# A change to a kernel

A Trainium2 kernel in raw Bass. Each change is traced through the code before it is run; then its result is given, and at the end why.

## The inputs

From the reference program:

~~~python
kernel_name = 'mk_flamingo_gated_d2_seqx_r8_5139f5'
~~~

The reference program's inputs, by name, type and shape:

~~~text
x: float32 [4, 256, 256]
ctx_1024: float32 [4, 256, 128]
g_xattn: float32 [2]
g_ffn: float32 [2]
L0_xattn_Wq: float32 [128, 128]
L0_xattn_bq: float32 [128]
L0_xattn_Wk: float32 [128, 128]
L0_xattn_bk: float32 [128]
L0_ffn_gate_weight: float32 [32, 256]
L0_ffn_gate_up_proj: float32 [32, 192, 256]
L0_ffn_down_proj: float32 [32, 256, 96]
L1_xattn_Wq: float32 [256, 2048]
L1_xattn_Wk: float32 [128, 2048]
L1_xattn_Wv: float32 [128, 2048]
L1_xattn_Wo: float32 [2048, 256]
L1_xattn_gq: float32 [128]
L1_xattn_gk: float32 [128]
L1_ffn_gate_w: float32 [704, 256]
L1_ffn_up_w: float32 [704, 256]
L1_ffn_down_w: float32 [256, 704]
L1_ffn_gate_s: float32 [704]
L1_ffn_up_s: float32 [704]
L1_ffn_down_s: float32 [256]
~~~

## The kernel

This version passes the check below. Parts that the changes do not touch are left out, as marked.

~~~python
from contextlib import ExitStack
import concourse.bass as bass
from concourse import mybir
P = 128
BATCH, SEQ, DIM, CDIM = 4, 256, 256, 128
TOK = BATCH * SEQ
TILES = TOK // P
HALF = 512
HTILES = HALF // P
KT = DIM // P
OT_ = DIM // P
EXPERTS, TOPK, INTER = 32, 8, 96
THRESHOLD = 0.8
GROUP = 4
GROUPS = EXPERTS // GROUP
PARTS = INTER // 32
MW = 3 * DIM
HEADS, HD = 16, 128
FF = 704
FFT = FF // P
FFR = FF - FFT * P
EPS = 1e-5
# ... lines 23 to 26 left out
ALU = mybir.AluOpType
ACT = mybir.ActivationFunctionType
AX = mybir.AxisListType
BQ, BK, GQ, GK, DS, GS = 0, 1, 2, 3, 4, 6
US = GS + FFT
TAIL = US + FFT
NCOLS = TAIL + 1
class Signal:
    def __init__(self, sem):
        self.sem, self.n = sem, 0
    def on(self, ins, by=1):
        ins.then_inc(self.sem, by)
        self.n += by
        return self.n
def flamingo(nc, x_d, ctxn_d, ctxT_d, w0_d, cols_d, tailg_d, tailu_d, gates_d, gw_d, moe_d,
             wq_d, wk_d, wv_d, wo_d, wff_d, w2t_d, out_d, comb_d):
    ctx = ExitStack()
    with ctx:
        base = (nc.sbuf_base + 31) // 32 * 32
        top = [0]
        def place(name, shape, dt=F32, at=None):
            size = 4 if dt != BF16 else 2
            for s in shape[1:]:
                size *= s
            size = (size + 31) // 32 * 32
            off = top[0] if at is None else at
            if at is None:
                top[0] += size
            ends[name] = off + size
            assert base + off + size <= nc.sbuf_usable_end, (name, off + size)
            return nc.alloc_sbuf_tensor_at(name, list(shape), dt, offset=base + off)
        ends = {}
        def sem(name):
            return ctx.enter_context(nc.semaphore(name))
        bank = [ctx.enter_context(nc.psum_tensor(f"bank{i}", [P, 512], F32)) for i in range(8)]
        x = place("x", [P, TILES, DIM])
        lnat = top[0]
        xln = place("xln", [P, TILES, DIM])
        OT = [place(f"OT{h}", [P, OT_, HALF], at=lnat + h * 4096) for h in range(2)]
# ... lines 66 to 69 left out
        kraw = place("kraw", [P, TILES, HEADS * HD])
# ... lines 71 to 85 left out
        kst = place("kst", [P, 4])
        kss = place("kss", [P, TILES, HEADS])
# ... lines 88 to 94 left out
        zeros = place("zeros", [P, 512], BF16)
        R = top[0]
# ... lines 97 to 99 left out
        A = place("A", [P, TILES, SEQ], at=phat + 16384)
        AT = place("AT", [P, BATCH, 2, SEQ], at=phat + 24576)
# ... lines 102 to 123 left out
        r8 = place("r8", [P, TILES], at=o + 4128)
        combT = place("combT", [EXPERTS, TOK], at=o + 4608)
        CE = place("CE", [P, GROUPS, TOK], at=phat)
        whi = [place(f"whi{t}", [P, MW], F32R, at=R + 3072 * t) for t in range(PARTS)]
        wlo = [place(f"wlo{t}", [P, MW], F32R, at=R + 9216 + 3072 * t) for t in range(PARTS)]
        act = [place(f"act{h}", [P, HALF], at=R + 18432 + 2048 * h) for h in range(2)]
        hid = [place(f"hid{h}", [P, HALF], at=R + 22528 + 2048 * h) for h in range(2)]
        hidhi = [place(f"hidhi{h}", [P, HALF], F32R, at=R + 26624 + 2048 * h) for h in range(2)]
        hidlo = [place(f"hidlo{h}", [P, HALF], F32R, at=R + 30720 + 2048 * h) for h in range(2)]
        ksq = place("ksq", [P, 4 * HD], at=R + 34816)
        wraw = [place(f"wraw{t}", [P, MW], at=R + 37888 + 3072 * t) for t in range(PARTS)]
        wv = place("wv", [P, HEADS, CDIM], at=R + 47104)
        wo = place("wo", [P, HEADS, DIM], at=R + 55296)
        a3 = [R]
        def put3(name, shape, dt=F32):
            t = place(name, shape, dt, at=a3[0])
            a3[0] = ends[name]
            return t
        ctxhi = put3("ctxhi", [P, TILES, CDIM], F32R)
# ... lines 143 to 166 left out
        WFT = 2 * FFT + 1 + FFT
# ... lines 168 to 172 left out
        S = {}
        def signal(name):
            if name not in S:
                S[name] = Signal(sem(name))
            return S[name]
        NIT = GROUPS * PARTS
        ld_small, ld_ctxT, ld_x, ld_ctxn, ld_k, ld_gw, ld_v, ld_ff = [
            sem(n) for n in ("ld_small", "ld_ctxT", "ld_x", "ld_ctxn", "ld_k", "ld_gw", "ld_v", "ld_ff")]
        const = sem("const")
# ... lines 182 to 186 left out
        xt_tr = sem("xt_tr"); xt_hi = sem("xt_hi"); xt_lo = sem("xt_lo"); x_new = sem("x_new")
        ot_a = sem("ot_a"); ot_v = sem("ot_v"); ot_tr = sem("ot_tr")
        vch = sem("vch")
# ... lines 190 to 194 left out
        w_ld = [sem(f"w_ld{t}") for t in range(PARTS)]
        w_hi = sem("w_hi"); w_lo = sem("w_lo")
        g_mm = sem("g_mm"); u_mm = sem("u_mm"); silu = sem("silu"); weighted = sem("weighted")
        h_ok = sem("h_ok"); h_hi = sem("h_hi"); h_lo = sem("h_lo"); down = sem("down")
        sq_ok = sem("sq_ok"); sq_raw = sem("sq_raw"); sq_sum = sem("sq_sum"); rk_ok = sem("rk_ok")
# ... lines 200 to 209 left out
        def f32(ap):
            return ap.bitcast(F32)
        def three(mm, out, wh_, wl_, mhi, mlo, start, stop):
            mm(out, wl_, mhi, start=start, stop=False, skip_group_check=True)
            mm(out, wh_, mhi, start=False, stop=False, skip_group_check=True)
            return mm(out, wh_, mlo, start=False, stop=stop, skip_group_check=True)
        def apart(engine, sem_, value):
            engine.wait_ge(sem_, value)
        def tile_cols(i, n=P):
            return slice(i * n, (i + 1) * n)
        LAST = 2 * HEADS - 1
        def all_heads(engine, step):
            for h in range(2):
                for N in ((0, 1), (HEADS, HEADS + 1))[h]:
                    step(N % HEADS, h, N % 2, N)
                with engine.Fori(1, HEADS // 2 - 2) as pair:
                    for par in range(2):
                        step(2 * pair + par, h, par, None)
                for N in range(h * HEADS + HEADS - 4, (h + 1) * HEADS):
                    step(N % HEADS, h, N % 2, N)
        def ahead(n, h, d):
            N = n + h * HEADS + d
            return (N % HEADS, N // HEADS, N) if isinstance(n, int) else (n + d, h, N)
        BACK = {HEADS - 4: (1, 0), HEADS - 3: (1, 1), 2 * HEADS - 4: (2, 0), 2 * HEADS - 3: (2, 1)}
        TURN = {HEADS - 2: (3, 0), HEADS - 1: (3, 1), 2 * HEADS - 2: (4, 0), 2 * HEADS - 1: (4, 1)}
        PIECE = 384
        HPB = (4, 5, 6, 7, 4, 5, 7, 7)
        block = ctx.enter_context(nc.Block())
        @block.sync
        def _(sp):
# ... lines 240 to 249 left out
            def load_expert_tile(m, t, first):
                if not first:
                    apart(sp, ld_x, 16)
                    sp.wait_ge(w_lo, (m - 1) * PARTS + t + 1)
                sp.dma_start(wraw[t][:], moe_d[bass.ts(m * PARTS + t, P), :]).then_inc(w_ld[t], 16)
# ... lines 255 to 258 left out
            sp.wait_ge(combT_out, 2)
            sp.dma_start(comb_d, combT[:]).then_inc(comb_st, 16)
            sp.wait_ge(comb_st, 16)
            for m in range(GROUPS):
# ... lines 263 to 267 left out
            def load_wq(n, N):
                if not (isinstance(N, int) and N == 0):
                    apart(sp, ld_x, 16)
                    sp.wait_ge(wq_s, N)
                sp.dma_start(wqraw[:], wq_d[:, bass.ts(n, KT * HD)]).then_inc(wq_ld, 16)
            def load_ph(n, N):
                if not (isinstance(N, int) and N == 0):
                    apart(sp, ld_x, 16)
                    sp.wait_ge(omm, N)
                for dst, src in ((phhi, PHhi), (phlo, PHlo)):
                    sp.dma_start(f32(dst[:]), f32(src[:].rearrange("p h o -> p (h o)")[:, bass.ts(n, DIM)])).then_inc(ph_ld, 16)
            def head_loads(n, h, par, at):
                n2, _, N2 = ahead(n, h, 2)
                if not isinstance(N2, int) or N2 <= LAST:
                    load_wq(n2, N2)
                if at == 0:
                    sp.wait_ge(p_lo, 4)
                load_ph(n, n + h * HEADS)
                if at == 1:
                    sp.wait_ge(p_lo, 8)
                    sp.dma_start(wff[:, 0:WFT, :].rearrange("p a b -> p (a b)"), wff_d).then_inc(ld_ff, 16)
                    sp.dma_start(wff[FFR:2 * FFR, WFT, :], w2t_d).then_inc(ld_ff, 16)
            sp.wait_ge(down, 2 * NIT)
            load_wq(0, 0)
            load_wq(1, 1)
            all_heads(sp, head_loads)
            for i in range(4):
                sp.wait_ge(x_new, 4 * 3 + i + 1)
                sp.dma_start(out_d.rearrange("(t p) d -> p t d", p=P)[:, 2 * i:2 * i + 2, :],
                             x[:, 2 * i:2 * i + 2, :]).then_inc(st_out, 16)
            sp.wait_ge(st_out, 64)
        @block.gpsimd
        def _(pool):
            nc.gpsimd.memset(ident[:], 0.0).then_inc(pch, 1)
            nc.gpsimd.memset(mhalf[:], -0.5).then_inc(const, 1)
            nc.gpsimd.memset(ones[:], 1.0).then_inc(const, 1)
            pool.wait_ge(pch, 1)
            nc.gpsimd.affine_select(out=ident[:], in_=ident[:], compare_op=ALU.not_equal, fill=1.0, base=0,
                                    pattern=[[-1, P]], channel_multiplier=1).then_inc(const, 1)
            pool.wait_ge(csp_a, 1)
            nc.gpsimd.tensor_tensor(ctxTlo[:], ctxT[:], f32(ctxThi[:]), ALU.subtract).then_inc(csp_p, 1)
            pool.wait_ge(csp_a, 2)
            nc.gpsimd.tensor_tensor(wklo[:], wk[:], f32(wkhi[:]), ALU.subtract).then_inc(csp_p, 1)
            ch = [1]
            def rstd_of(group):
                k, tt = group
                pool.wait_ge(ln_var, k + 1)
                nc.gpsimd.tensor_scalar(veps[:, tt:tt + 2], mv[:, tt:tt + 2, 1], EPS, 1.0, ALU.add, ALU.mult).then_inc(pch, 1)
                ch[0] += 1
                pool.wait_ge(pch, ch[0])
                nc.gpsimd.tensor_tensor(rstd[:, tt:tt + 2], veps[:, tt:tt + 2], mhalf[:, 0:2], ALU.pow).then_inc(ln_rstd, 1)
            for b in range(BATCH):
                rstd_of((b, 2 * b))
            for b in range(BATCH):
                rstd_of((4 + b, 2 * b))
            def hidden_low(n2, h):
                pool.wait_ge(h_hi, n2 + 1)
                nc.gpsimd.tensor_tensor(hidlo[h][:], hid[h][:], f32(hidhi[h][:]), ALU.subtract).then_inc(h_lo, 1)
            def split_low(it, t):
                pool.wait_ge(w_hi, it + 1)
                nc.gpsimd.tensor_tensor(wlo[t][:], wraw[t][:], f32(whi[t][:]), ALU.subtract).then_inc(w_lo, 1)
            def key_scale(m, c):
                nc.gpsimd.tensor_tensor(rk[:, bass.ds(m, 1), c * 4:(c + 1) * 4].rearrange("p a b -> p (a b)"),
                                        kss[:, bass.ds(m, 1), c * 4:(c + 1) * 4].rearrange("p a b -> p (a b)"),
                                        mhalf[:, 0:4], ALU.pow).then_inc(rk_ok, 1)
            def moe_pool(m, first=False, last=False):
                for t in range(PARTS):
                    it = m * PARTS + t
                    if not (first and t == 0):
                        hidden_low(it * 2 - 1, 1)
                    hidden_low(it * 2, 0)
                    if not (last and t > 0):
                        split_low(it + 2, (t + 2) % PARTS)
                    for c in ([t] if t < PARTS - 1 else [t, t + 1]):
                        if not (first and t == 0):
                            pool.wait_ge(sq_sum, m * 4 + c)
                        kv = kraw[:, bass.ds(m, 1), c * 512:(c + 1) * 512].rearrange("p a b -> p (a b)")
                        nc.gpsimd.tensor_tensor(ksq[:], kv, kv, ALU.mult).then_inc(sq_ok, 1)
                        if c > 0:
                            key_scale(m, c - 1)
                        elif not first:
                            key_scale(m - 1, 3)
            for t in range(2):
                split_low(t, t)
            pool.wait_ge(k_out, 32)
            moe_pool(0, first=True)
            with pool.Fori(1, GROUPS - 1) as m:
                moe_pool(m)
            moe_pool(GROUPS - 1, last=True)
            hidden_low(2 * NIT - 1, 1)
            pool.wait_ge(sq_sum, 4 * TILES)
            key_scale(TILES - 1, 3)
            for b in range(2):
                rstd_of((8 + b, 2 * b))
            pool.wait_ge(csp, 1)
            nc.gpsimd.tensor_tensor(ctxlo[:], ctxn[:], f32(ctxhi[:]), ALU.subtract).then_inc(csp, 1)
            def norm_keys(n, H, N):
                nc.gpsimd.tensor_tensor(
                    kn[:], kraw[:, H * HTILES:(H + 1) * HTILES, bass.ts(n, HD)],
                    rk[:, H * HTILES:(H + 1) * HTILES, bass.ds(n, 1)].broadcast_to([P, HTILES, HD]),
                    ALU.mult).then_inc(kn_ok, 1)
            def query_scale(N, par):
                pool.wait_ge(q_ssout, N + 1)
                nc.gpsimd.tensor_tensor(qsc[par][:], qss[:], mhalf[:, 0:HTILES], ALU.pow).then_inc(q_sc, 1)
            def softmax_norm(N, par, b):
                pool.wait_ge(s_rec, 2 * N + b + 1)
                pm = Pm[par][:, b]
                nc.gpsimd.tensor_tensor(pm, pm, prec[par][:, b, :].unsqueeze(2).broadcast_to([P, 2, SEQ]),
                                        ALU.mult).then_inc(s_norm, 1)
            def query_weights_low(N):
                pool.wait_ge(wq_h, N + 1)
                nc.gpsimd.tensor_tensor(wqlo[:].rearrange("p a b -> p (a b)"), wqraw[:],
                                        f32(wqhi[:].rearrange("p a b -> p (a b)")), ALU.subtract).then_inc(wq_s, 1)
            def head_pool(n, h, par, at):
                N = n + h * HEADS
                if at is None or at + 2 <= LAST:
                    pool.wait_ge(kt_tr, N + 2)
                    norm_keys(*ahead(n, h, 2))
                softmax_norm(N, par, 0)
# ... lines 387 to 390 left out
                if h == 1 and at is None:
                    pool.wait_ge(ff_hi, n - 1)
                    flat = "p a b -> p (a b)"
                    c = bass.ts(n - 2, PIECE)
                    nc.gpsimd.tensor_tensor(wflo[:].rearrange(flat)[:, c], wff[:].rearrange(flat)[:, c],
                                            f32(wfhi[:].rearrange(flat)[:, c]), ALU.subtract).then_inc(ff_lo, 1)
                if at == 2 * HEADS - 4:
                    pool.wait_ge(ff_hi, 12)
                    nc.gpsimd.tensor_tensor(wflo2[:, 0, :], wff[:, WFT - 1, :], f32(wfhi[:, WFT - 1, :]),
                                            ALU.subtract).then_inc(ff_lo, 1)
                    pool.wait_ge(ff_lo, 11)
                    r = slice(FFR, 2 * FFR)
# ... lines 403 to 413 left out
            query_scale(0, 0)
            pool.wait_ge(kt_tr, 1)
            norm_keys(1, 0, 1)
            all_heads(pool, head_pool)
# ... lines 418 to 420 left out
        def _(s):
            act_ = nc.scalar.activation
            s.wait_ge(ld_ctxT, 32)
            act_(ctxThi[:], ctxT[:], ACT.Copy).then_inc(csp_a, 1)
            s.wait_ge(ld_small, 64)
            for h in range(2):
                s.wait_ge(proj, h + 1)
                act_(q0[:, tile_cols(h, HALF)], bank[h][:], ACT.Identity, bias=cols[:, BQ:BQ + 1]).then_inc(q0_out, 1)
            act_(tg[:], gates[:], ACT.Tanh).then_inc(tgr, 1)
            for b in range(BATCH):
                s.wait_ge(a_max, b + 1)
# ... lines 432 to 435 left out
                if b == 0:
                    s.wait_ge(ld_k, 16)
                    act_(wkhi[:], wk[:], ACT.Copy).then_inc(csp_a, 1)
            for b in range(BATCH):
                s.wait_ge(at_tr, b + 1)
                act_(AT[:, b].rearrange("p a b -> p (a b)"), bank[b][:], ACT.Copy).then_inc(at_out, 1)
            def key_chunk(ck):
                for tt in range(TILES):
                    s.wait_ge(kmm, ck * TILES + tt + 1)
                    act_(kraw[:, tt, bass.ts(ck, 512)], bank[4 + tt % 4][:], ACT.Copy).then_inc(k_out, 1)
            def xt_high(k, banks, half, kts=range(KT)):
                for kt in kts:
                    s.wait_ge(xt_tr, 2 * k + kt + 1)
                    act_(XThi[:, kt, tile_cols(half, HALF)], bank[banks[kt]][:], ACT.Copy).then_inc(xt_hi, 1)
            with s.Fori(0, 2) as ck:
                key_chunk(ck)
            xt_high(0, (0, 1), 0)
            xt_high(1, (2, 3), 1)
            s.wait_ge(lg_sub, 1)
            act_(lg[:], lg[:], ACT.Exp).then_inc(lg_exp, 1)
            with s.Fori(2, 4) as ck:
                key_chunk(ck)
            def moe_act(m, first=False):
                for t in range(PARTS):
                    for h in range(2):
                        n2 = (m * PARTS + t) * 2 + h
                        s.wait_ge(g_mm, n2 + 1)
                        if not (first and t == 0):
                            s.wait_ge(h_ok, n2 - 1)
                        act_(act[h][:], bank[4 + 2 * h][:], ACT.Silu).then_inc(silu, 1)
                        if first and t == 0 and h == 1:
                            for hh in range(2):
                                s.wait_ge(comb_tr, hh + 1)
                                act_(combT[:, tile_cols(hh, HALF)], bank[1 + hh][0:EXPERTS, :], ACT.Copy).then_inc(combT_out, 1)
                        if not (first and t == 0 and h == 0):
                            split_hidden(n2 - 1, 1 - h, first and n2 <= 2)
            def split_hidden(n2, h, first):
                s.wait_ge(h_ok, n2 + 1)
                if not first:
                    s.wait_ge(down, n2 - 1)
                act_(hidhi[h][:], hid[h][:], ACT.Copy).then_inc(h_hi, 1)
            moe_act(0, first=True)
            with s.Fori(1, GROUPS) as m:
                moe_act(m)
            split_hidden(2 * NIT - 1, 1, False)
            def block_end(k, acc, scale):
                act_(OT[k % 2][:, 0, :], bank[acc][:], ACT.Copy, scale=scale).then_inc(ot_a, 1)
            for h in range(2):
                s.wait_ge(down, 2 * NIT - 1 + h)
                block_end(h, h, tg[:, 1:2])
            def head_product_high(j):
                s.wait_ge(pmm, j + 1)
                act_(PHhi[:, 2 * j:2 * j + 2, :].rearrange("p a b -> p (a b)"), bank[HPB[j]][:], ACT.Copy).then_inc(p_hi, 1)
            for j in range(4):
                head_product_high(j)
            act_(ctxhi[:], ctxn[:], ACT.Copy).then_inc(csp, 1)
            xt_high(2, (0, 2), 0)
            def keys_high(N):
                s.wait_ge(kt_tr, N + 1)
                act_(khi[:], bank[3][:], ACT.Copy, scale=gain[:, 0:1]).then_inc(k_hi, 1)
            def query_high(N):
                s.wait_ge(q_mm, N + 1)
                act_(qhi[:], bank[2][:], ACT.Copy).then_inc(q_hi, 1)
                act_(qsq[:], bank[2][:], ACT.Square).then_inc(q_sq, 1)
            def softmax_exp(N, par, b, first):
                s.wait_ge(s_bias, 2 * N + b + 1)
                if not first:
                    s.wait_ge(pt_tr, 2 * N - 3 + b)
                for i in range(2):
                    act_(Pm[par][:, b, i, :], bank[4 + b][:, tile_cols(i, SEQ)], ACT.Exp, bias=nbias[:, b, i:i + 1],
                         scale=qsc[par][:, 2 * b + i:2 * b + i + 1], accum_out=psumr[:, b, i:i + 1]).then_inc(s_exp, 1)
            def probs_high(N, b):
                s.wait_ge(pt_tr, 2 * N + b + 1)
                act_(PThi[:, b].rearrange("p a b -> p (a b)"), bank[6 + b][:], ACT.Copy).then_inc(pt_hi, 1)
            def out_high(N):
                s.wait_ge(av, N + 1)
                act_(ohi[:], bank[3][:], ACT.Copy).then_inc(o_hi, 1)
            def head_act(n, h, par, at):
                N = n + h * HEADS
# ... lines 515 to 545 left out
            def ff_act(H, i):
                k = H * (FFT + 1) + i
                G, U = 4 + 2 * (i % 2), 5 + 2 * (i % 2)
                s.wait_ge(f_g, k + 1)
                if k >= 2:
                    s.wait_ge(f_h, k - 1)
                if i < FFT:
                    act_(act[i % 2][:], bank[G][:], ACT.Silu, scale=cols[:, GS + i:GS + i + 1]).then_inc(f_silu, 1)
                else:
                    act_(act[i % 2][FFR:2 * FFR, :], bank[G][0:FFR, :], ACT.Silu,
                         scale=cols[0:FFR, TAIL:NCOLS]).then_inc(f_silu, 1)
            def ff_high(H, i):
                k = H * (FFT + 1) + i
                s.wait_ge(f_h, k + 1)
                if k >= 2:
                    s.wait_ge(f_down, k - 1)
                r = slice(0, P) if i < FFT else slice(FFR, 2 * FFR)
                act_(hidhi[i % 2][r, :], hid[i % 2][r, :], ACT.Copy).then_inc(f_hi, 1)
# ... lines 564 to 574 left out
        def _(v):
            V = nc.vector
            ch = [0]
            def step(ins):
                ins.then_inc(vch, 1)
                ch[0] += 1
            def settle():
                v.wait_ge(vch, ch[0])
            lnk = [0]
            def ln_stats(tt):
                for t in (tt, tt + 1):
                    step(V.bn_stats(stats[:, t, :], x[:, t, :]))
                settle()
                V.bn_aggr(mv[:, tt, :], stats[:, tt, :]).then_inc(vch, 1)
                V.bn_aggr(mv[:, tt + 1, :], stats[:, tt + 1, :]).then_inc(ln_var, 1)
                ch[0] += 1
                settle()
            def ln_apply(k, tt):
                v.wait_ge(ln_rstd, k + 1)
                for t in (tt, tt + 1):
                    V.tensor_scalar(xln[:, t, :], x[:, t, :], mv[:, t, 0:1], rstd[:, t:t + 1],
                                    ALU.subtract, ALU.mult).then_inc(ln_out, 1)
            def xt_low(k, banks, half, kts=range(KT)):
                for kt in kts:
                    v.wait_ge(xt_hi, 2 * k + kt + 1)
                    c = tile_cols(half, HALF)
                    V.tensor_tensor(XTlo[:, kt, c], bank[banks[kt]][:], f32(XThi[:, kt, c]), ALU.subtract).then_inc(xt_lo, 1)
# ... lines 602 to 645 left out
            def bc(ap, shape):
                return ap.unsqueeze(2).broadcast_to(shape)
# ... lines 648 to 699 left out
            step(V.tensor_tensor(rw8[:], rw8[:], bc(r8[:], E8), ALU.mult))
            settle()
            full = [P, TILES, EXPERTS, TOPK]
            step(V.tensor_tensor(eq[:], idxf[:].unsqueeze(2).broadcast_to(full),
                                 iota32[:].unsqueeze(1).unsqueeze(3).broadcast_to(full), ALU.is_equal))
            settle()
            step(V.tensor_tensor(eq[:], eq[:], rw8[:].unsqueeze(2).broadcast_to(full), ALU.mult))
            settle()
            V.tensor_reduce(comb[:], eq[:], AX.X, ALU.add).then_inc(comb_ok, 1)
            def split_high(it, t, m, free):
                v.wait_ge(w_ld[t], 16 * (m + 1))
                if free:
                    v.wait_ge(down, it * 2 - 4)
                V.tensor_copy(whi[t][:], wraw[t][:]).then_inc(w_hi, 1)
            def hidden(m, n2, h, first):
                v.wait_ge(silu, n2 + 1)
                V.tensor_tensor(act[h][:], act[h][:], CE[:, bass.ds(m, 1), tile_cols(h, HALF)].rearrange("p a b -> p (a b)"),
                                ALU.mult).then_inc(weighted, 1)
                v.wait_ge(u_mm, n2 + 1)
                v.wait_ge(weighted, n2 + 1)
                if not first:
                    v.wait_ge(h_lo, n2 - 1)
                V.tensor_tensor(hid[h][:], bank[5 + 2 * h][:], act[h][:], ALU.mult).then_inc(h_ok, 1)
            def moe_vec(m, first=False, last=False):
                for t in range(PARTS):
                    it = m * PARTS + t
                    for h in range(2):
                        hidden(m, it * 2 + h, h, first and t == 0)
                    if not (last and t > 0):
                        nx = t + 2
                        split_high(it + 2, nx % PARTS, m + nx // PARTS, not (first and t == 0))
                    for c in ([t] if t < PARTS - 1 else [t, t + 1]):
                        v.wait_ge(sq_ok, m * 4 + c + 1)
                        V.tensor_reduce(kst[:], ksq[:].rearrange("p (h d) -> p h d", d=HD),
                                        AX.X, ALU.add).then_inc(sq_raw, 1)
                        v.wait_ge(sq_raw, m * 4 + c + 1)
                        V.tensor_scalar(kss[:, bass.ds(m, 1), c * 4:(c + 1) * 4].rearrange("p a b -> p (a b)"), kst[:],
                                        HD * EPS, None, ALU.add).then_inc(sq_sum, 1)
            v.wait_ge(kmm, 32)
            v.wait_ge(csp_p, 2)
            step(V.memset(zeros[:].bitcast(F32), 0.0))
            settle()
            for t in range(2):
                split_high(t, t, 0, False)
            v.wait_ge(ce_ld, 16 * GROUPS)
            moe_vec(0, first=True)
            with v.Fori(1, GROUPS - 1) as m:
                moe_vec(m)
            moe_vec(GROUPS - 1, last=True)
            def block_end(k, acc, scale):
                V.tensor_scalar(OT[k % 2][:, 1, :], bank[acc][:], scale, None, ALU.mult).then_inc(ot_v, 1)
            def residual(k, i, b):
                tt = (k % 2) * HTILES + 2 * i
                v.wait_ge(ot_tr, 2 * k + i + 1)
                xb = x[:, tt:tt + 2, :].rearrange("p a b -> p (a b)")
                V.tensor_tensor(xb, bank[b][:], xb, ALU.add).then_inc(x_new, 1)
                if k < 4:
                    v.wait_ge(x_new, 4 + 2 * k + i + 1)
                    ln_stats(tt)
            def ln_half(k):
                for i in range(2):
                    ln_apply(2 * k + 4 + i, (k % 2) * HTILES + 2 * i)
            for h in range(2):
                v.wait_ge(down, 2 * NIT - 1 + h)
                block_end(h, 2 + h, tg[:, 1:2])
            def head_product_low(j):
                v.wait_ge(p_hi, j + 1)
                ph = PHhi[:, 2 * j:2 * j + 2, :].rearrange("p a b -> p (a b)")
                pl = PHlo[:, 2 * j:2 * j + 2, :].rearrange("p a b -> p (a b)")
                V.tensor_tensor(pl, bank[HPB[j]][:], f32(ph), ALU.subtract).then_inc(p_lo, 1)
            def query_weights_high(N, ld):
                v.wait_ge(wq_ld, ld)
                if not (isinstance(N, int) and N == 0):
                    v.wait_ge(q_mm, N)
                w = wqhi[:].rearrange("p a b -> p (a b)")
                V.tensor_copy(w, wqraw[:]).then_inc(wq_h, 1)
            def keys_low(N):
                v.wait_ge(k_hi, N + 1)
                V.scalar_tensor_tensor(out=klo[:], in0=bank[3][:], scalar=gain[:, 0:1], in1=f32(khi[:]),
                                       op0=ALU.mult, op1=ALU.subtract).then_inc(k_lo, 1)
            def query_low(N):
                v.wait_ge(q_sq, N + 1)
                V.tensor_tensor(qlo[:], bank[2][:], f32(qhi[:]), ALU.subtract).then_inc(q_lo, 1)
            def query_squares(N):
                v.wait_ge(q_ss, N + 1)
                V.tensor_scalar(qss[:], bank[6][:, 0:HTILES], HD * EPS, None, ALU.add).then_inc(q_ssout, 1)
            def softmax_bias(N, par, b):
                v.wait_ge(s_mm, 2 * N + b + 1)
                V.tensor_reduce(smax[:, b, :], bank[4 + b][:].rearrange("p (i m) -> p i m", i=2), AX.X,
                                ALU.max).then_inc(s_max, 1)
                v.wait_ge(s_max, 2 * N + b + 1)
                v.wait_ge(q_sc, N + 1)
                V.scalar_tensor_tensor(out=nbias[:, b, :], in0=smax[:, b, :], scalar=-1.0, in1=qsc[par][:, 2 * b:2 * b + 2],
                                       op0=ALU.mult, op1=ALU.mult).then_inc(s_bias, 1)
            def softmax_recip(N, par, b):
                v.wait_ge(s_exp, 4 * N + 2 * b + 2)
                V.reciprocal(prec[par][:, b, :], psumr[:, b, :]).then_inc(s_rec, 1)
            def probs_low(N, b):
                v.wait_ge(pt_hi, 2 * N + b + 1)
                V.tensor_tensor(PTlo[:, b].rearrange("p a b -> p (a b)"), bank[6 + b][:],
                                f32(PThi[:, b].rearrange("p a b -> p (a b)")), ALU.subtract).then_inc(pt_lo, 1)
            def out_low(N):
                v.wait_ge(o_hi, N + 1)
                V.tensor_tensor(olo[:], bank[3][:], f32(ohi[:]), ALU.subtract).then_inc(o_lo, 1)
            flat = "p a b -> p (a b)"
            def head_vec(n, h, par, at):
                N = n + h * HEADS
# ... lines 807 to 863 left out
            def ff_vec(H, i):
                k = H * (FFT + 1) + i
                G, U = 4 + 2 * (i % 2), 5 + 2 * (i % 2)
# ... lines 867 to 871 left out
                if i < FFT:
                    V.scalar_tensor_tensor(out=hid[i % 2][:], in0=bank[U][:], scalar=cols[:, US + i:US + i + 1],
                                           in1=act[i % 2][:], op0=ALU.mult, op1=ALU.mult).then_inc(f_h, 1)
                else:
                    r = slice(FFR, 2 * FFR)
                    V.scalar_tensor_tensor(out=hid[i % 2][r, :], in0=bank[G][r, :], scalar=cols[r, TAIL:NCOLS],
                                           in1=act[i % 2][r, :], op0=ALU.mult, op1=ALU.mult).then_inc(f_h, 1)
                v.wait_ge(f_hi, k + 1)
                r = slice(0, P) if i < FFT else slice(FFR, 2 * FFR)
                V.tensor_tensor(hidlo[i % 2][r, :], hid[i % 2][r, :], f32(hidhi[i % 2][r, :]), ALU.subtract).then_inc(f_lo, 1)
            for k in range(2 * (FFT + 1)):
                ff_vec(k // (FFT + 1), k % (FFT + 1))
# ... lines 884 to 901 left out
        def _(pe):
            mm, tr = nc.tensor.matmul, nc.tensor.transpose
            pe.wait_ge(ld_ctxT, 32)
            for j in range(4):
                mm(bank[j][:], w0[:, tile_cols(j // 2)], ctxT[:, tile_cols(j % 2, HALF)],
                   start=True, stop=True).then_inc(proj, 1)
            for b in range(BATCH):
                pe.wait_ge(q0_out, b // 2 + 1)
                pe.wait_ge(k0_out, b // 2 + 1)
                for i in range(2):
                    ins = mm(bank[4 + b][:, tile_cols(i, SEQ)], q0[:, tile_cols(2 * b + i)], k0[:, tile_cols(b, SEQ)],
                             start=True, stop=True)
                ins.then_inc(energy, 1)
            pe.wait_ge(const, 3)
            for b in range(BATCH):
                pe.wait_ge(ln_out, 2 * b + 2)
                pe.wait_ge(a_exp, 2 * b + 2)
                for j in range(2):
                    for i in range(2):
                        ins = tr(bank[4 + b][:, j * SEQ + i * P:j * SEQ + (i + 1) * P], xln[:, 2 * b + i, tile_cols(j)], ident[:])
                ins.then_inc(xt0_tr, 1)
                pe.wait_ge(a_norm, 2 * b + 2)
                for j in range(2):
# ... lines 925 to 927 left out
            for b in range(BATCH):
# ... lines 929 to 934 left out
                ins.then_inc(mix, 1)
            def key_chunk(ck, first=False):
                for tt in range(TILES):
                    if not (first and tt < 4):
                        pe.wait_ge(k_out, ck * TILES + tt - 3)
                    c = tile_cols(tt)
                    three(mm, bank[4 + tt % 4][:], ctxThi[:, c], ctxTlo[:, c], wkhi[:, bass.ts(ck, 512)],
                          wklo[:, bass.ts(ck, 512)], True, True).then_inc(kmm, 1)
            def xt_transpose(k, banks, half, kts=range(KT)):
                pe.wait_ge(ln_out, 8 + 4 * k + 4)
                for kt in kts:
                    for i in range(HTILES):
                        ins = tr(bank[banks[kt]][:, tile_cols(i)], xln[:, half * HTILES + i, tile_cols(kt)], ident[:])
                    ins.then_inc(xt_tr, 1)
            pe.wait_ge(csp_p, 2)
            key_chunk(0, first=True)
            key_chunk(1)
# ... lines 952 to 956 left out
            for tt in range(TILES):
                pe.wait_ge(xt_lo, 2 if tt < HTILES else 4)
                for kt in range(KT):
                    ins = three(mm, bank[0][:, tile_cols(tt, EXPERTS)], XThi[:, kt, tile_cols(tt)], XTlo[:, kt, tile_cols(tt)],
# ... lines 961 to 977 left out
            def down_half(it, t, h, last):
                n2 = it * 2 + h
                pe.wait_ge(h_lo, n2 + 1)
                for o in range(OT_):
                    w = slice(2 * DIM + o * P, 2 * DIM + (o + 1) * P)
                    ins = three(mm, bank[2 * o + h][:], whi[t][:, w], wlo[t][:, w], hidhi[h][:], hidlo[h][:], False, last)
                ins.then_inc(down, 1)
# ... lines 985 to 995 left out
            def moe_pe(m, last=False):
                for t in range(PARTS):
                    it = m * PARTS + t
                    end = last and t == PARTS - 1
                    for h in range(2):
                        if not end:
                            gate_up(it + 1, (t + 1) % PARTS, h, False)
                        down_half(it, t, h, end)
# ... lines 1004 to 1006 left out
            def block_back(k, i, b):
                pe.wait_ge(ot_a, k + 1)
                pe.wait_ge(ot_v, k + 1)
                for j in range(2):
                    for o in range(OT_):
                        ins = tr(bank[b][:, j * DIM + o * P:j * DIM + (o + 1) * P],
                                 OT[k % 2][:, o, tile_cols(2 * i + j)], ident[:])
                ins.then_inc(ot_tr, 1)
            def head_product(j):
                for i in range(2):
                    ins = mm(bank[HPB[j]][:, tile_cols(i, DIM)], wv[:, 2 * j + i, :], wo[:, 2 * j + i, :],
                             start=True, stop=True)
                ins.then_inc(pmm, 1)
# ... lines 1020 to 1027 left out
            def keys_T(N):
                pe.wait_ge(kn_ok, N + 1)
                for i in range(HTILES):
                    ins = tr(bank[3][:, tile_cols(i)], kn[:, i, :], ident[:])
                ins.then_inc(kt_tr, 1)
            def queries(N, H):
                pe.wait_ge(wq_s, N + 1)
                c = tile_cols(H, HALF)
                for kt in range(KT):
                    ins = three(mm, bank[2][:], wqhi[:, kt, :], wqlo[:, kt, :], XThi[:, kt, c], XTlo[:, kt, c],
                                kt == 0, kt == KT - 1)
                ins.then_inc(q_mm, 1)
            def query_squares(N):
                pe.wait_ge(q_sq, N + 1)
                for i in range(HTILES):
                    ins = mm(bank[6][:, i:i + 1], qsq[:, tile_cols(i)], ones[:], start=True, stop=True)
                ins.then_inc(q_ss, 1)
            def scores(N):
                pe.wait_ge(k_lo, N + 1)
                pe.wait_ge(q_lo, N + 1)
                for b in range(2):
                    if not (isinstance(N, int) and N == 0):
                        pe.wait_ge(s_exp, 4 * N - 2 + 2 * b)
                    kc = tile_cols(b, SEQ)
                    for i in range(2):
                        qc = tile_cols(2 * b + i)
                        ins = three(mm, bank[4 + b][:, tile_cols(i, SEQ)], qhi[:, qc], qlo[:, qc], khi[:, kc], klo[:, kc],
                                    True, True)
                    ins.then_inc(s_mm, 1)
            def at_last(N):
                return isinstance(N, int) and N == LAST
            def probs_T(N, par):
                for b in range(2):
                    pe.wait_ge(s_norm, 2 * N + b + 1)
                    if b == 0:
                        pe.wait_ge(q_ssout, 2 * HEADS if at_last(N) else N + 2)
                    if not (isinstance(N, int) and N == 0):
                        pe.wait_ge(pt_lo, 2 * N - 1 + b)
                    for j in range(2):
                        for i in range(2):
                            ins = tr(bank[6 + b][:, j * SEQ + i * P:j * SEQ + (i + 1) * P], Pm[par][:, b, i, tile_cols(j)], ident[:])
                    ins.then_inc(pt_tr, 1)
            def weighted_context(N, H):
                pe.wait_ge(k_lo, 2 * HEADS if isinstance(N, int) and N + 2 > LAST else N + 3)
                for b in range(2):
                    pe.wait_ge(pt_lo, 2 * N + b + 1)
                    for j in range(2):
                        tt = H * HTILES + 2 * b + j
                        ins = three(mm, bank[3][:, tile_cols(b, SEQ)], ctxhi[:, tt, :], ctxlo[:, tt, :],
                                    PThi[:, b, j, :], PTlo[:, b, j, :], j == 0, j == 1)
                ins.then_inc(av, 1)
            def head_output(N, last):
                pe.wait_ge(o_lo, N + 1)
                pe.wait_ge(ph_ld, 32 * (N + 1))
                for o in range(OT_):
                    ins = three(mm, bank[o][:], phhi[:, tile_cols(o)], phlo[:, tile_cols(o)], ohi[:], olo[:], False, last)
                ins.then_inc(omm, 1)
            def open_output():
                for o in range(OT_):
                    mm(bank[o][:], zeros[:, 0:P], zeros[:], start=True, stop=False, skip_group_check=True)
            def head_pe(n, h, par, at):
                N = n + h * HEADS
# ... lines 1090 to 1140 left out
            def ff_gate_up(H, i):
                k = H * (FFT + 1) + i
                G, U = 4 + 2 * (i % 2), 5 + 2 * (i % 2)
                if k >= 2:
                    pe.wait_ge(f_h, k - 1)
                c = tile_cols(H, HALF)
                for j in range(2 if i < FFT else 1):
                    for kt in range(KT):
                        ins = three(mm, bank[(G, U)[j]][:], wfhi[:, 2 * i + j, tile_cols(kt)], wflo[:, 2 * i + j, tile_cols(kt)],
                                    XThi[:, kt, c], XTlo[:, kt, c], kt == 0, kt == KT - 1)
                    ins.then_inc((f_g, f_u)[j], 1)
            def ff_down(H, i):
                k = H * (FFT + 1) + i
                pe.wait_ge(f_lo, k + 1)
                r = slice(0, P) if i < FFT else slice(FFR, 2 * FFR)
                t = 2 * FFT + 1 + i
                for o in range(OT_):
                    low = wflo[:, t, tile_cols(o)] if i < FFT - 1 else wflo2[r, i - FFT + 1, tile_cols(o)]
                    ins = three(mm, bank[o][:], wfhi[r, t, tile_cols(o)], low,
                                hidhi[i % 2][r, :], hidlo[i % 2][r, :], i == 0, i == FFT)
                ins.then_inc(f_down, 1)
# ... lines 1162 to 1184 left out
def kernel(**inputs):
# ... lines 1186 to 1189 left out
    T = np.ascontiguousarray
# ... lines 1191 to 1225 left out
    args = [nc.dram_tensor(k, v.shape, F32, kind="ExternalInput").ap() for k, v in arrays.items()]
    args.append(nc.dram_tensor("result", (TOK, DIM), F32, kind="ExternalOutput").ap())
    args.append(nc.dram_tensor("combine", (EXPERTS, TOK), F32, kind="Internal").ap())
# ... lines 1229 to 1232 left out
~~~

## The check

Each version is built for the chip and then run in the instruction-level simulator with its race detector on. The run must end, and the outputs must be finite and agree with the reference within bounds. A version can fail by a data race, a semaphore race, a deadlock, NaN or inf, wrong values, a read of memory that it has not written, or a refusal by the build. The simulator fills memory that was never written with NaN and refuses most reads of bytes that still belong to an earlier tile. The race detector takes semaphore waits and drains, with what follows from them, as order. Queue order serves between TensorE's matmuls and transposes, except in the row-tile case below; on another engine it does not order a compute instruction's write after an earlier compute instruction's read, whatever the distance. It also counts as data races, when nothing orders them, two engines on one PSUM bank and 32-partition quadrant, reads included; two matmuls from different row tiles of one tiling mode into one bank and quadrant; and two Pool instructions in which different Q7 cores both read or both write the same 16 partitions, the cores being counted from each operand's start partition. A wait on an engine's compute instruction covers its earlier compute instructions. Most reads of SBUF or PSUM bytes last written under another tensor's name are refused, padding included.

## Change 1, to the kernel above

~~~diff
--- before.py
+++ after.py
@@ -320,9 +320,6 @@
                 rstd_of((b, 2 * b))
             for b in range(BATCH):
                 rstd_of((4 + b, 2 * b))
-            def hidden_low(n2, h):
-                pool.wait_ge(h_hi, n2 + 1)
-                nc.gpsimd.tensor_tensor(hidlo[h][:], hid[h][:], f32(hidhi[h][:]), ALU.subtract).then_inc(h_lo, 1)
             def split_low(it, t):
                 pool.wait_ge(w_hi, it + 1)
                 nc.gpsimd.tensor_tensor(wlo[t][:], wraw[t][:], f32(whi[t][:]), ALU.subtract).then_inc(w_lo, 1)
@@ -330,31 +327,30 @@
                 nc.gpsimd.tensor_tensor(rk[:, bass.ds(m, 1), c * 4:(c + 1) * 4].rearrange("p a b -> p (a b)"),
                                         kss[:, bass.ds(m, 1), c * 4:(c + 1) * 4].rearrange("p a b -> p (a b)"),
                                         mhalf[:, 0:4], ALU.pow).then_inc(rk_ok, 1)
-            def moe_pool(m, first=False, last=False):
+            def key_squares(m, c, first=False):
+                if not first:
+                    pool.wait_ge(sq_sum, m * 4 + c)
+                kv = kraw[:, bass.ds(m, 1), c * 512:(c + 1) * 512].rearrange("p a b -> p (a b)")
+                nc.gpsimd.tensor_tensor(ksq[:], kv, kv, ALU.mult).then_inc(sq_ok, 1)
+            def moe_pool(m, last=False):
                 for t in range(PARTS):
                     it = m * PARTS + t
-                    if not (first and t == 0):
-                        hidden_low(it * 2 - 1, 1)
-                    hidden_low(it * 2, 0)
+                    if not last:
+                        for c in ([t] if t < PARTS - 1 else [t, t + 1]):
+                            key_squares(m + 1, c)
+                            key_scale(*((m + 1, c - 1) if c else (m, 3)))
                     if not (last and t > 0):
                         split_low(it + 2, (t + 2) % PARTS)
-                    for c in ([t] if t < PARTS - 1 else [t, t + 1]):
-                        if not (first and t == 0):
-                            pool.wait_ge(sq_sum, m * 4 + c)
-                        kv = kraw[:, bass.ds(m, 1), c * 512:(c + 1) * 512].rearrange("p a b -> p (a b)")
-                        nc.gpsimd.tensor_tensor(ksq[:], kv, kv, ALU.mult).then_inc(sq_ok, 1)
-                        if c > 0:
-                            key_scale(m, c - 1)
-                        elif not first:
-                            key_scale(m - 1, 3)
             for t in range(2):
                 split_low(t, t)
-            pool.wait_ge(k_out, 32)
-            moe_pool(0, first=True)
-            with pool.Fori(1, GROUPS - 1) as m:
+            for c in range(4):
+                pool.wait_ge(k_out, 8 * c + 1)
+                key_squares(0, c, first=c == 0)
+                if c:
+                    key_scale(0, c - 1)
+            with pool.Fori(0, GROUPS - 1) as m:
                 moe_pool(m)
             moe_pool(GROUPS - 1, last=True)
-            hidden_low(2 * NIT - 1, 1)
             pool.wait_ge(sq_sum, 4 * TILES)
             key_scale(TILES - 1, 3)
             for b in range(2):
@@ -455,29 +451,43 @@
             act_(lg[:], lg[:], ACT.Exp).then_inc(lg_exp, 1)
             with s.Fori(2, 4) as ck:
                 key_chunk(ck)
-            def moe_act(m, first=False):
-                for t in range(PARTS):
-                    for h in range(2):
-                        n2 = (m * PARTS + t) * 2 + h
-                        s.wait_ge(g_mm, n2 + 1)
-                        if not (first and t == 0):
-                            s.wait_ge(h_ok, n2 - 1)
-                        act_(act[h][:], bank[4 + 2 * h][:], ACT.Silu).then_inc(silu, 1)
-                        if first and t == 0 and h == 1:
-                            for hh in range(2):
-                                s.wait_ge(comb_tr, hh + 1)
-                                act_(combT[:, tile_cols(hh, HALF)], bank[1 + hh][0:EXPERTS, :], ACT.Copy).then_inc(combT_out, 1)
-                        if not (first and t == 0 and h == 0):
-                            split_hidden(n2 - 1, 1 - h, first and n2 <= 2)
-            def split_hidden(n2, h, first):
+            def activate(n2, h, free):
+                s.wait_ge(g_mm, n2 + 1)
+                if free:
+                    s.wait_ge(h_ok, n2 - 1)
+                act_(act[h][:], bank[4 + 2 * h][:], ACT.Silu).then_inc(silu, 1)
+            def hidden_high(n2, h, free):
                 s.wait_ge(h_ok, n2 + 1)
-                if not first:
+                if free:
                     s.wait_ge(down, n2 - 1)
                 act_(hidhi[h][:], hid[h][:], ACT.Copy).then_inc(h_hi, 1)
+            def split_high(it, t, m, free):
+                s.wait_ge(w_ld[t], 16 * (m + 1))
+                if free:
+                    s.wait_ge(down, it * 2 - 4)
+                act_(whi[t][:], wraw[t][:], ACT.Copy).then_inc(w_hi, 1)
+            def moe_act(m, first=False, last=False):
+                for t in range(PARTS):
+                    it = m * PARTS + t
+                    start = first and t == 0
+                    for h in range(2):
+                        if not start:
+                            activate(it * 2 + h, h, True)
+                        hidden_high(it * 2 + h, h, not start)
+                    if not (last and t > 0):
+                        nx = t + 2
+                        split_high(it + 2, nx % PARTS, m + nx // PARTS, not start)
+            for t in range(2):
+                split_high(t, t, 0, False)
+            for h in range(2):
+                activate(h, h, False)
+            for h in range(2):
+                s.wait_ge(comb_tr, h + 1)
+                act_(combT[:, tile_cols(h, HALF)], bank[1 + h][0:EXPERTS, :], ACT.Copy).then_inc(combT_out, 1)
             moe_act(0, first=True)
-            with s.Fori(1, GROUPS) as m:
+            with s.Fori(1, GROUPS - 1) as m:
                 moe_act(m)
-            split_hidden(2 * NIT - 1, 1, False)
+            moe_act(GROUPS - 1, last=True)
             def block_end(k, acc, scale):
                 act_(OT[k % 2][:, 0, :], bank[acc][:], ACT.Copy, scale=scale).then_inc(ot_a, 1)
             for h in range(2):
@@ -706,44 +716,37 @@
             step(V.tensor_tensor(eq[:], eq[:], rw8[:].unsqueeze(2).broadcast_to(full), ALU.mult))
             settle()
             V.tensor_reduce(comb[:], eq[:], AX.X, ALU.add).then_inc(comb_ok, 1)
-            def split_high(it, t, m, free):
-                v.wait_ge(w_ld[t], 16 * (m + 1))
-                if free:
-                    v.wait_ge(down, it * 2 - 4)
-                V.tensor_copy(whi[t][:], wraw[t][:]).then_inc(w_hi, 1)
-            def hidden(m, n2, h, first):
+            def hidden(m, n2, h):
                 v.wait_ge(silu, n2 + 1)
                 V.tensor_tensor(act[h][:], act[h][:], CE[:, bass.ds(m, 1), tile_cols(h, HALF)].rearrange("p a b -> p (a b)"),
                                 ALU.mult).then_inc(weighted, 1)
                 v.wait_ge(u_mm, n2 + 1)
                 v.wait_ge(weighted, n2 + 1)
-                if not first:
-                    v.wait_ge(h_lo, n2 - 1)
                 V.tensor_tensor(hid[h][:], bank[5 + 2 * h][:], act[h][:], ALU.mult).then_inc(h_ok, 1)
-            def moe_vec(m, first=False, last=False):
+            def hidden_low(n2, h):
+                v.wait_ge(h_hi, n2 + 1)
+                V.tensor_tensor(hidlo[h][:], hid[h][:], f32(hidhi[h][:]), ALU.subtract).then_inc(h_lo, 1)
+            def key_sums(m, c):
+                v.wait_ge(sq_ok, m * 4 + c + 1)
+                V.tensor_reduce(kst[:], ksq[:].rearrange("p (h d) -> p h d", d=HD), AX.X, ALU.add).then_inc(sq_raw, 1)
+                v.wait_ge(sq_raw, m * 4 + c + 1)
+                V.tensor_scalar(kss[:, bass.ds(m, 1), c * 4:(c + 1) * 4].rearrange("p a b -> p (a b)"), kst[:],
+                                HD * EPS, None, ALU.add).then_inc(sq_sum, 1)
+            def moe_vec(m, last=False):
                 for t in range(PARTS):
-                    it = m * PARTS + t
                     for h in range(2):
-                        hidden(m, it * 2 + h, h, first and t == 0)
-                    if not (last and t > 0):
-                        nx = t + 2
-                        split_high(it + 2, nx % PARTS, m + nx // PARTS, not (first and t == 0))
-                    for c in ([t] if t < PARTS - 1 else [t, t + 1]):
-                        v.wait_ge(sq_ok, m * 4 + c + 1)
-                        V.tensor_reduce(kst[:], ksq[:].rearrange("p (h d) -> p h d", d=HD),
-                                        AX.X, ALU.add).then_inc(sq_raw, 1)
-                        v.wait_ge(sq_raw, m * 4 + c + 1)
-                        V.tensor_scalar(kss[:, bass.ds(m, 1), c * 4:(c + 1) * 4].rearrange("p a b -> p (a b)"), kst[:],
-                                        HD * EPS, None, ALU.add).then_inc(sq_sum, 1)
+                        n2 = (m * PARTS + t) * 2 + h
+                        hidden(m, n2, h)
+                        if not last and (h == 0 or t == PARTS - 1):
+                            key_sums(m + 1, t + h)
+                        hidden_low(n2, h)
             v.wait_ge(kmm, 32)
-            v.wait_ge(csp_p, 2)
             step(V.memset(zeros[:].bitcast(F32), 0.0))
             settle()
-            for t in range(2):
-                split_high(t, t, 0, False)
+            for c in range(4):
+                key_sums(0, c)
             v.wait_ge(ce_ld, 16 * GROUPS)
-            moe_vec(0, first=True)
-            with v.Fori(1, GROUPS - 1) as m:
+            with v.Fori(0, GROUPS - 1) as m:
                 moe_vec(m)
             moe_vec(GROUPS - 1, last=True)
             def block_end(k, acc, scale):
~~~

### Trace

1. The diff, hunk by hunk.
- Pool: `hidden_low` goes. `key_squares` is new, and key work runs one group ahead: group 0 before the loop, m+1 inside it. Touches `ksq`, `rk`, `kss`, `sq_ok`, `sq_sum`, `rk_ok`, `w_lo`.
- ACT: `split_hidden` becomes `hidden_high`. `split_high` arrives and writes `whi`, increments `w_hi`. The first two `activate` calls and the `combT` copies move ahead of the loop, and the last group is peeled.
- Vector: `split_high`, `wait_ge(csp_p, 2)` and the `h_lo` wait go. `hidden_low` and `key_sums` arrive, with key sums of group 0 before the `ce_ld` wait.

2. Key counts, GROUPS = TILES = 8. Pool issues 4 squares for group 0, then 4 for each m = 0..6, making 32. Vector sums are (m+1, 0), (m+1, 1), (m+1, 2) at h = 0 and (m+1, t+h = 3) at t = 2, h = 1: the same order and 32 in all. `rk_ok` gets 3 + 28 + 1 = 32, as before. `key_scale(m, 3)` follows `key_squares(m + 1, 0)`, which waits `sq_sum` at 4(m+1), so its `kss` bytes are written.

3. Is `ksq` or `kst` overwritten early? Each later square waits `sq_sum, m * 4 + c`, after the reduction of the previous one. The `kst` write waits `sq_ok` m*4+c+1, which Pool gives only after that `sq_sum`, so the previous `kst` read is over. Closed by the `sq_sum` wait.

4. `hid[h]` is now read and rewritten on Vector, and `wait_ge(h_lo, n2 - 1)` is gone. For n2 = 2, `hidden_low(0)` reads hid0 and `hidden(2)` writes it. Queue order does not order that. `v.wait_ge(weighted, n2 + 1)` waits on a Vector instruction issued after `hidden_low(0)`, and such a wait covers earlier ones. The write is ordered; the same holds for n2 = 3 and n2 = 47.

5. `hidlo[h]` against the PE read in `down_half`: Vector waits `h_hi` n2+1, whose ACT copy waited `down` n2-1, covering half n2-2. n2 = 0 and 1 are first uses. `hidhi` is guarded by the same `down` wait, and PE had waited `h_lo`, so Vector's read of `hidhi` is over too. `act[h]` is rewritten after `h_ok` n2-1. These close.

6. `whi` on ACT: `split_high(it + 2, ...)` waits `down` at 2*it, both halves of it-1, the last user of that slot. it = 1 waits 2; it = 21 waits 42. `w_ld` values: t = 1 gives tile 0 and 16*(m+2), the second load. The reload of `wraw` waits `w_lo`, which follows Pool's wait on `w_hi`, so ACT's read is over. An fp32 Copy into F32R on ACT is a legal form.

7. Without `csp_p`, can `whi` overwrite live key operands? ACT comes from `key_chunk`, having waited `kmm` 32. PE waited `csp_p` 2 before its key matmuls, so Pool's subtractions are behind it. The routing scratch offsets are partly left out; printed offsets show no overlap.

8. Deadlock? it = 0: Vector `hidden(0)` gives `h_ok` 1; Pool's `key_squares(1, 0)` needs only `sq_sum` 4; `hidden_high(0)` and `hidden_low(0)` follow; `hidden(1)`; then ACT splits tile 2 (`w_hi` 3) and Pool gives `w_lo` 3 for `gate_up(2, ...)`. At t = 2 Pool holds at `key_squares(1, 3)` for `sq_sum` 7, which `hidden(4)` plus `key_sums(1, 2)` supplies; of Pool's signals `gate_up(2, 0)` needs just `w_lo` 3. At m = 7 no key work is waited on; `split_low` reaches 23, 24 in total. No cycle appears in the printed lines.

9. The removed Vector block also carried an order to other engines. Before: `step(V.memset(zeros[:].bitcast(F32), 0.0))`, `settle()`, then `split_high` with `then_inc(w_hi, 1)`. So `w_hi` 1 meant that `zeros` was written; Pool's `split_low` passed it into `w_lo`, and PE's expert matmuls consume both weights. Now `w_hi` comes from ACT, whose `split_high(0, 0)` waits only `w_ld` after its key chunks.

10. Who reads `zeros`, and when first? `down_half` always passes `start=False`, so banks 0 to 3 must be opened or zeroed before it; the printed opening idiom is `mm(bank[o][:], zeros[:, 0:P], zeros[:], start=True, ...)`. `moe_pe` contains no opening, so that matmul likely comes before `moe_pe(0)`, in lines left out (`gate_up` too). The Trainium skill's PSUM page says that a matmul without `first_mm` adds wherever the bit is set, so an opening is required, or the page's other idiom, a VectorE memset of the PSUM region to 0.0 first and no `first_mm` on any matmul.

11. Does another chain reach PE after the memset? `comb_ok` is incremented before it. `comb_tr` and `combT_out` follow from `comb_ok`, so they do not cover it. The memset increments only `vch`. `key_sums` increments `sq_sum`, but Pool's first two `split_low` calls precede its `sq_sum` waits, so `w_lo` 1 and 2 carry nothing. `silu` 1 and 2 come from ACT without a Vector wait. The first Vector signal after the memset that reaches PE by a printed line is `h_ok` or `h_lo`, inside `moe_pe`, after the opening. An explicit PE wait on `vch` would close this, but no printed line records such a value.

12. Would the values be bad? The memset is issued after `comb_ok`, while PE's opening follows transposes or ACT copies, so it may well land in time. The detector judges order, and this pair, a Vector write and a TensorE read of `zeros`, has none in what is printed.

13. Weighing: slot reuse, counts and progress close. The surviving fault is the lost order from the memset of `zeros` to the opening matmuls, formerly carried by `w_hi`. It rests partly on where the opening stands, which is left out but forced before `moe_pe`. The forecast is a data race on `zeros`; a hidden direct wait would instead let the version through.

Verdict before the run: it fails with a data race (chance of passing: 36 in 100).

### Result

The version failed with a data race.

~~~text
RaceCondition: Single-core race (core 0)
READ(zeros_80) without proper synchronization with prior op WRITE(zeros_80) which is DVE instruction #127, but this READ is only synchronized with DVE instructions through #126.
Prior Instruction I-2080 : DVE Memset wait:S[kmm]>=32 out=[dt.float32@zeros_80_set:[[256, 128], [1, 256]]] mode=Const constant=0  update:S[vch]++1
Current Instruction I-3420 :  PE Matmult wait:S[combT_out]>=2 out=[dt.float32@bank0_set:[[512, 128], [1, 512]]] in=[dt.bfloat16@zeros_80_set:[[512, 128], [1, 512]], dt.bfloat16@zeros_80_set:[[512, 128], [1, 128]]] start_tensor_calc=True stop_tensor_calc=False tile_size=(128, 128) tile_position=(0, 0) 
~~~

## Trying a fix

Steps 9 to 11 found this. DVE #127 is I-2080, the `zeros` memset; PE's opening matmul I-3420 waits `combT_out` 2, reaching only DVE #126. ACT's wait on `sq_sum` 1 before the `combT` copies puts the memset behind `combT_out` and moves no write.

~~~diff
--- before.py
+++ after.py
@@ -482,4 +482,5 @@
             for h in range(2):
                 activate(h, h, False)
+            s.wait_ge(sq_sum, 1)
             for h in range(2):
                 s.wait_ge(comb_tr, h + 1)
~~~

`key_sums(0, 0)` is issued after the memset, so `sq_sum` 1 covers it and `combT_out` 2 carries that order to PE. The new wait should not deadlock: ACT has already issued both weight splits and all key copies, on which Pool's first square depends, and Vector waits for `ce_ld` only after `key_sums`. No count changes. The remaining risk is a later fault in the rearranged expert loop that this race hid. Chance of passing: 86 in 100.

The patched version passed the check.

The run confirms that `sq_sum` 1 orders the memset before PE's reads of `zeros`; the patched version was not run on a chip. It cures the race but over-orders: the `combT` copies do not read `zeros`, and of what the new wait adds PE's opening matmuls need only the memset, yet both now also wait for Pool's first square and Vector's first key sum. Issuing the memset before `comb_ok`'s reduction would be narrower, though untried. Pool's first square itself waits `k_out` 1, the first copy; it depends on all key copies through the two `split_low` calls before it, which wait `w_hi` 1 and 2, given by ACT after its key copies.

## Why change 1 failed

Only waits and drains, with what follows from them, order two engines: that is the check's rule. Before the change, Vector's `then_inc(w_hi, 1)` came after the memset and `settle()`, so `w_hi` carried the memset through Pool's `split_low` towards PE. The PE wait on `w_lo` that would receive it is in lines left out. The Trainium skill's architecture page calls unsynchronised access to the same memory a real hazard, so a chip could open the accumulators with stale bytes. How often it would is not run.

The trace in hindsight. The forecast of the trace was right. Steps 9 and 11 decided it, and the message confirms that `comb_tr` and `combT_out` do "not cover it".

Recounted and holding: 32 key chunks, 32 `rk_ok`, `down` waits 2 and 42, `sq_sum` 7, 24 `split_low` calls.

Step 10 inferred the place of the opening, which is in left-out lines; the message fits that. Step 8 guessed at `gate_up`'s waits, and step 7 left the routing scratch open. The patched version keeps the weight slots, the ACT splits and the place of `ksq`, so the check accepts all three with the added wait. Step 12's doubt about timing is not run.

To carry over. When a block that increments a semaphore moves to another engine, list what its old engine had finished before that increment, here the memset of `zeros`, and find a chain of waits, kept or new, for each reader that relied on it.
